# A change to a kernel

A Trainium2 kernel in Tile for eight cores. Each change is traced through the code before it is run; then its result is given, and at the end why.

## The inputs

From the reference program:

~~~python
kernel_name = 'mk_flamingo_gated_d1_seqx_r2_9a1a53'
~~~

The reference program's inputs, by name, type and shape, before any split over the cores:

~~~text
x: bfloat16 [8, 512, 512]
ctx_1024: bfloat16 [8, 512, 512]
g_xattn: bfloat16 [1]
g_ffn: bfloat16 [1]
L0_xattn_w_sim: bfloat16 [1536]
L0_xattn_b_sim: bfloat16 [1]
L0_xattn_W_qv: bfloat16 [2048, 512]
L0_xattn_b_qv: bfloat16 [512]
L0_ffn_Wq: bfloat16 [512, 512]
L0_ffn_Wk: bfloat16 [512, 512]
L0_ffn_Ws: bfloat16 [512, 40]
L0_ffn_Wd: bfloat16 [512, 40]
L0_ffn_Wv: bfloat16 [5, 512, 64]
L0_ffn_Wo: bfloat16 [5, 64, 512]
~~~

## The kernel

This version passes the check below. Parts that the changes do not touch are left out, as marked.

~~~python
import concourse.bass as bass
import concourse.tile as tile
from concourse import mybir
from concourse.libnrt import get_dma_mask_from_physical, logical_to_physical_core_id, PhysicalAddress
from concourse.masks import make_identity
BF = mybir.dt.bfloat16
F32 = mybir.dt.float32
ALU = mybir.AluOpType
ACTF = mybir.ActivationFunctionType
AX = mybir.AxisListType
ENG = mybir.EngineType
NT, D, H, E_, DH = 4, 512, 8, 5, 64
SHIFT = 35.0
R_LO, R_HI = 4e-31, 1e26
GROUPS = ((0,), (1,), (2,), (3,))
HALF, TREE, PARTS = (2, 3), (0, 1, 2, 3), (3,)
ORDER = """
H20 H21 H22 H00 H01 X22 LA2 LG2 H02 X20 H10 H11 XN2 LA0 TR2 H12 LG0 XT2 XN0 X21 XV2 TR0 H30 LA1 H31
XC2 XT0 GL2:A LG1 GT2 XN1 H32 TR1 K2 X23 XT1 KE2:A LA3 VM2 VG2 Q0 XV1 LG3 QE0:A XN3 XV0 XC1 GL1:V
@late XC0 GL0:A S02 GT0 VF2:G TR3 VG1 VG0 Q1 XT3 K3 E02 QE1:A KE3:A VM1 S12 E12 XV3 VF1:G S13 XC3 K0
GL3:V VM0 GT3 VF0:G E13 S03 K1 KE0:A S10 VG3 E03 KE1:A VM3 S00 E10 VF3:V Q2 S11 Q3 E00 QE2:A E11
S201 S01 PV11 E201 PV10 QE3:V RS11 E01 MO11:G RS10 MO10:G AN11:V S210 AN10:V S200 E210 PV01 PG11
PG10 CR1:V PO10 PV00 E200 S211 RS01 RS00 MO01:V MO00:G S310 AN00:V AN01:A PV20 CR0:G E211 PO01 CS0
RS20 CF0 S300 PG00 E310 PG01 CS1 PO00 E300 PV21 CF1 RS21 MO20:G AN20:A AN21:A S301 S311 MO21:G PO11
E301 GD0 OA0 CT0:A PO20 PG21 PG20 PO21 PV30 OB0 RS30 FN0 MO30:G OA1 CR2:G E311 SD0 AN30:A CT1:A GD1
CS2 PO30 PG30 CF2 OB1 FN1 PV31 RS31 AN31:A OA2 SD1 CT2:A CR3:V GD2 MO31:G OB2 OA30 PO31 PG31 OA31
CT3:A FN2 OB30 CS3 CF3 FN30 OB31 FN31 SD2 GD3 SD3
"""
def input_shard_spec():
    b = ("core_a", "core_b", "hbm")
    return {"x": (b, None, None), "ctx_1024": (b, None, None)}
def kernel(tc, ins, outs):
    nc = tc.nc
# ... lines 34 to 41 left out
    ):
        early = tc.sbuf_pool(name="early", bufs=1)
        ep = early.__enter__()
        x_sb = ep.tile([128, NT, D], BF, name="x_sb")
        c_sb = ep.tile([128, NT, D], BF, name="c_sb")
        x_v = x[0].rearrange("(p n) d -> p n d", n=NT)
        c_v = ctx[0].rearrange("(p n) d -> p n d", n=NT)
        wrow = ep.tile([12, 128], BF, name="wrow")
        bqb = ep.tile([128, D], BF, name="bqb")
        gg = cp.tile([128, 2], BF, name="gg")
# ... lines 52 to 57 left out
        wqv = ep.tile([128, 4, NT, D], BF, name="wqv")
# ... lines 59 to 64 left out
        wv = cp.tile([128, NT, 400], BF, name="wv")
# ... lines 66 to 72 left out
        wqk = cp.tile([128, 2, NT, D], BF, name="wqk")
        nc.sync.dma_start(wqk[:, 0], ins["L0_ffn_Wq"].rearrange("(c p) d -> p c d", p=128))
        nc.sync.dma_start(wqk[:, 1], ins["L0_ffn_Wk"].rearrange("(c p) d -> p c d", p=128))
        wo = cp.tile([128, 3, D], BF, name="wo")
# ... lines 77 to 79 left out
        warm = cp.tile([128, D], BF, name="warm")
        idf = cp.tile([128, 128], F32, name="idf")
        ident = cp.tile([128, 128], BF, name="ident")
        ones_r = cp.tile([1, 128], F32, name="ones_r")
        ones_b = cp.tile([128, 128], BF, name="ones_b")
        v_sb = cp.tile([128, NT, H, 65], BF, name="v_sb")
        mhalf = cp.tile([128, 1], F32, name="mhalf")
        nshift = cp.tile([128, 1], F32, name="nshift")
        dummy = cp.tile([128, 1], F32, name="dummy")
        wcol = cp.tile([128, 12], F32, name="wcol")
        w1b = cp.tile([128, 4], BF, name="w1b")
        e_sb = ep.tile([128, NT, D], BF, name="e_sb")
        eT = ep.tile([128, NT, D], BF, name="eT")
        cT = ep.tile([128, NT, D], BF, name="cT")
        epT = ep.tile([128, NT, D], BF, name="epT")
        tg = cp.tile([128, 2], F32, name="tg")
        tbq = ep.tile([128, D], F32, name="tbq")
        w1s = ep.tile([128, NT, D], BF, name="w1s")
        w4s = ep.tile([128, NT, D], BF, name="w4s")
        w14 = w4s
        nm = cp.tile([128, NT], F32, name="nm")
        pT = ep.tile([128, NT, NT, 128], BF, name="pT")
        hqT = cT
        ehT = epT
        x2 = cp.tile([128, NT, D], F32, name="x2")
        xnT = cp.tile([128, NT, 4, 128], BF, name="xnT")
        qk = cp.tile([128, NT, 2, 4, 128], BF, name="qk")
        mask_o = cp.tile([128, NT, H, E_, 2], BF, name="mask_o")
        fin = cp.tile([128, NT, D], BF, name="fin")
        rsall = cp.tile([128, NT, H], F32, name="rsall")
        flag = cp.tile([1, len(GROUPS)], mybir.dt.int32, name="flag")
        pTx = cp.tile([128, NT, NT, H, 128], BF, name="pTx")
        def sl(it):
            return slice(it * 128, (it + 1) * 128)
        with tc.manual_schedule(engines={ENG.PE, ENG.Activation, ENG.DVE, ENG.Pool}):
# ... lines 115 to 123 left out
            def warmup(n):
                for _ in range(n):
                    nc.tensor.matmul(wm[:], warm[:, 0:128], warm[:])
            wm = psa.tile([128, D], F32, name="wm", tag="a")
            warmup(9)
            def bn(src):
                st = sp.tile([128, 6], F32, name="st")
                nc.vector.bn_stats(st[:], src)
                return st
            def rstd(mv, n):
                rs = sp.tile([128, n], F32, name="rs")
                nc.gpsimd.tensor_scalar(rs[:], mv[:, :, 1], 1e-5, None, ALU.add)
                nc.gpsimd.tensor_tensor(rs[:], rs[:], mhalf[:, 0:1].to_broadcast([128, n]), ALU.pow)
                return rs
            def aggr(st):
                mv = sp.tile([128, 1, 2], F32, name="mv")
                nc.vector.bn_aggr(mv[:, 0], st[:])
                return mv[:, 0], rstd(mv, 1)
            def apply(it, mv, rs):
                n = it % 2
                nc.vector.tensor_scalar(
                    e_sb[:, it, :], x_sb[:, it, :], mv[:, n, 0:1], rs[:, n : n + 1], ALU.subtract, ALU.mult
                )
            mva = sp.tile([128, 2, 2], F32, name="mva")
            mvb = sp.tile([128, 2, 2], F32, name="mvb")
# ... lines 149 to 162 left out
            with tc.psum_pool(name="psE", bufs=4) as psE:
                wm = psE.tile([128, D], F32, name="wm2", tag="s")
                for it in range(NT):
                    tag, pool = ("t", pst) if it < 2 else ("a", psa)
                    pt = pool.tile([128, 4, 128], BF, name="ptc", tag=tag)
# ... lines 168 to 172 left out
                wps = psE.tile([128, 12], BF, name="wps", tag="s")
# ... lines 174 to 178 left out
                def sim_tile(it, cs):
                    if cs[0] == 0:
                        st_ = psE.tile([128, D], F32, name="sim", tag="s")
                        sims.append(st_)
                    for c in cs:
                        nc.tensor.matmul(sims[it][:], epT[:, c, sl(it)], cT[:, c, :], start=c == 0, stop=c == NT - 1)
                pts = []
                for c in range(NT):
                    tag, pool = ("t", pst) if c < 2 else ("a", psa)
                    pt = pool.tile([128, NT, 128], BF, name="pte", tag=tag)
# ... lines 189 to 206 left out
                for c in range(NT):
                    nc.gpsimd.tensor_scalar(w1s[:, c, :], wqv[:, 0, c, :], tg[:, 0:1], None, ALU.mult)
                nc.gpsimd.tensor_scalar(tbq[:], bqb[:], tg[:, 0:1], None, ALU.mult)
                for it in range(NT):
                    nc.gpsimd.tensor_tensor(x2[:, it, :], x_sb[:, it, :], tbq[:], ALU.add)
                e1 = psa.tile([128, NT], F32, name="e1", tag="a")
                for it in range(NT):
# ... lines 214 to 217 left out
                wm = psa.tile([128, D], F32, name="wm", tag="a")
                ps, ss, rcs, dgs = {}, {}, {}, {}
                def mx(it):
                    nc.vector.tensor_reduce(nm[:, it : it + 1], sims[it][:], AX.X, ALU.max, negate=True)
                def ex(it):
                    ps[it] = wp.tile([128, D], BF, name="p", bufs=4)
                    ss[it] = sp.tile([128, 1], F32, name="s")
                    nc.scalar.activation(ps[it][:], sims[it][:], ACTF.Exp, bias=nm[:, it : it + 1], accum_out=ss[it][:])
                def rc(it):
                    rcs[it] = sp.tile([128, 1], F32, name="r")
                    nc.vector.reciprocal(rcs[it][:], ss[it][:])
                def dg(it):
                    dgs[it] = wp.tile([128, 128], BF, name="dg")
                    nc.vector.tensor_scalar(dgs[it][:], ident[:], rcs[it][:], None, ALU.mult)
                def ptr(it):
                    tag, pool = ("t", pst) if it < 2 else ("s", psE)
                    pt = pool.tile([128, 4, 128], F32, name="ptp", tag=tag)
                    for c in range(4):
                        nc.tensor.matmul(pt[:, c, :], ps[it][:, c * 128 : (c + 1) * 128], dgs[it][:])
                    return pt
# ... lines 238 to 253 left out
                z = cp.tile([128, NT], F32, name="z")
                nc.vector.tensor_tensor(z[:], e1[:], nm[:], ALU.subtract)
                rc(3)
                zm = cp.tile([128, 1], F32, name="zm")
                nc.vector.tensor_reduce(zm[:], z[:], AX.X, ALU.max)
                dg(3)
                zr = psa.tile([1, 128], F32, name="zr", tag="a")
# ... lines 261 to 264 left out
                zx = cp.tile([1, 1], F32, name="zx")
                nc.vector.tensor_reduce(zx[:], zr[:], AX.X, ALU.max, negate=True)
                zb = psa.tile([128, 1], F32, name="zb", tag="a")
                nc.tensor.matmul(zb[:], ones_r[:], zx[:])
                nc.vector.tensor_copy(pT[:, 3], pt3[:])
                nz = cp.tile([128, 1], F32, name="nz")
                nc.vector.tensor_copy(nz[:], zb[:])
                u = cp.tile([128, NT], BF, name="u")
                nc.scalar.activation(u[:], z[:], ACTF.Exp, bias=nz[:])
                def hq_mm(dc, hf):
                    hs = slice(hf * 256, hf * 256 + 256)
                    hq = psE.tile([128, 2, 128], F32, name="hq", tag="s")
                    for jt in range(NT):
                        nc.tensor.matmul(
                            hq[:], c_sb[:, jt, dc * 128 : (dc + 1) * 128], pT[:, 2 * hf : 2 * hf + 2, jt, :],
                            start=jt == 0, stop=jt == NT - 1,
                        )
                    nc.scalar.activation(
                        hqT[:, dc, hs], hq[:].rearrange("p a b -> p (a b)"), ACTF.Identity, scale=tg[:, 0:1]
                    )
                def eh(dc, hf):
                    hs = slice(hf * 256, hf * 256 + 256)
                    nc.vector.tensor_tensor(ehT[:, dc, hs], eT[:, dc, hs], hqT[:, dc, hs], ALU.mult)
                hq_mm(0, 0)
                hq_mm(1, 0)
                hb = psa.tile([128, 5], F32, name="hb", tag="a")
                for it in range(NT):
                    nc.tensor.matmul(hb[:, 4:5], ones_b[:], u[:, it : it + 1], start=it == 0, stop=it == NT - 1)
                for dc in range(NT):
                    for it in range(NT):
                        nc.tensor.matmul(
# ... lines 296 to 298 left out
                rt = cp.tile([128, 1], F32, name="rt")
                nc.vector.reciprocal(rt[:], hb[:, 4:5])
                hcb = cp.tile([128, NT], F32, name="hcb")
                nc.vector.tensor_scalar(hcb[:], hb[:, 0:4], rt[:], tg[:, 0:1], ALU.mult, ALU.mult)
                hq_mm(2, 0)
                eh(0, 0)
                eh(1, 0)
                hq_mm(3, 0)
                for c in (2, 3, 0, 1):
                    nc.vector.tensor_scalar(w4s[:, c, :], wqv[:, 3, c, :], hcb[:, c : c + 1], None, ALU.mult)
                    if c >= 2:
                        nc.gpsimd.tensor_tensor(w14[:, c, :], w4s[:, c, :], w1s[:, c, :], ALU.add)
                eh(2, 0)
                eh(3, 0)
                for c in (0, 1):
                    nc.vector.tensor_tensor(w14[:, c, :], w4s[:, c, :], w1s[:, c, :], ALU.add)
                for dc in range(NT):
                    hq_mm(dc, 1)
                    eh(dc, 1)
                nc.scalar.activation(tg[:, 1:2], gg[:, 1:2], ACTF.Tanh)
            with tc.psum_pool(name="pss", bufs=2) as pss:
                hcqs, xns, lns, xvs, gls, wves, prs, pss_, pds = {}, {}, {}, {}, {}, {}, {}, {}, {}
                grp = {0: (0, 0, 2), 1: (0, 1, 2), 2: (2, 0, 1), 3: (3, 0, 1)}
                def copy(e, dst, src):
                    if e == "A":
                        nc.scalar.copy(dst, src)
                    else:
                        nc.vector.tensor_copy(dst, src)
                def vg(e):
                    return nc.vector if e == "V" else nc.gpsimd
                def u_H(it, gi, e):
                    src, w = ((hqT, wqv[:, 1]), (ehT, wqv[:, 2]), (eT, w14))[gi]
                    if gi == 0:
                        hcqs[it] = psa.tile([128, D], F32, name="hcq", tag="a")
                    for c in range(NT):
                        nc.tensor.matmul(
                            hcqs[it][:], src[:, c, sl(it)], w[:, c, :], start=gi == 0 and c == 0, stop=gi == 2 and c == NT - 1
                        )
                def u_X2(it, _, e):
                    nc.vector.tensor_tensor(x2[:, it, :], hcqs[it][:], x2[:, it, :], ALU.add)
                def u_LA(it, _, e):
                    st = bn(x2[:, it, :])
                    mv = sp.tile([128, 1, 2], F32, name="mv")
                    nc.vector.bn_aggr(mv[:, 0], st[:])
                    nb = sp.tile([128, 1], F32, name="nb")
                    nc.vector.tensor_scalar(nb[:], mv[:, 0, 0:1], -1.0, None, ALU.mult)
                    lns[it] = mv, nb
                def u_LG(it, _, e):
                    mv, nb = lns[it]
                    rs = rstd(mv, 1)
                    nc.gpsimd.tensor_tensor(nb[:], nb[:], rs[:], ALU.mult)
                    lns[it] = nb, rs
                def u_XN(it, _, e):
                    nb, rs = lns[it]
                    xns[it] = wp.tile([128, D], BF, name="xn", bufs=4)
                    nc.scalar.activation(xns[it][:], x2[:, it, :], ACTF.Identity, bias=nb[:], scale=rs[:])
                def u_TR(it, _, e):
                    pss_["tr", it] = pt = pst.tile([128, 4, 128], BF, name="ptx", tag="t")
                    for c in range(4):
                        nc.tensor.transpose(pt[:, c, :], xns[it][:, c * 128 : (c + 1) * 128], ident[:])
                def u_XT(it, _, e):
                    nc.scalar.copy(xnT[:, it], pss_["tr", it][:])
                def u_XV(it, _, e):
                    pss_["xv", it] = pv = pst.tile([128, 400], F32, name="pv", tag="t")
                    for c in range(NT):
                        nc.tensor.matmul(pv[:], xnT[:, it, c, :], wv[:, c, :], start=c == 0, stop=c == NT - 1)
                def gl_of(it):
                    g, n, ng = grp[it]
                    if g not in gls:
                        gls[g] = (
                            wp.tile([128, ng, 16, E_], F32, name="gl", tag=f"gl{ng}"),
                            wp.tile([128, ng, 8, E_], F32, name="th", tag=f"th{ng}"),
                        )
                    return gls[g][0][:, n], gls[g][1][:, n]
                def u_XC(it, _, e):
                    pv = pss_["xv", it]
                    gl, th = gl_of(it)
                    xvs[it] = wp.tile([128, 320], BF, name="xv", bufs=4)
                    nc.scalar.copy(xvs[it][:], pv[:, 0:320])
                    nc.scalar.activation(th, pv[:, 320:360].rearrange("p (g e) -> p g e", e=E_), ACTF.Tanh, scale=0.5)
                def u_GL(it, _, e):
                    gl, th = gl_of(it)
                    copy(e or "V", gl, pss_["xv", it][:, 320:400].rearrange("p (g e) -> p g e", e=E_))
                def u_GT(g, _, e):
                    gl, th = gls[g]
                    ng = grp[g][2]
                    m1 = wp.tile([128, ng, 16], F32, name="m1", tag=f"m1{ng}")
                    nc.vector.tensor_reduce(m1[:], gl[:], AX.X, ALU.max)
                    nc.gpsimd.tensor_scalar(th[:], th[:], 0.5, 0.5, ALU.mult, ALU.add)
                    eq = wp.tile([128, ng, 16, E_], F32, name="eq", tag=f"eq{ng}")
# ... lines 389 to 392 left out
                    m2 = wp.tile([128, ng, 16], F32, name="m2", tag=f"m2{ng}")
                    nc.vector.tensor_reduce(m2[:], eq[:], AX.X, ALU.max)
                    mk = wp.tile([128, ng, 8, E_], F32, name="mk", tag=f"mk{ng}")
# ... lines 396 to 398 left out
                    wves[g] = wve = wp.tile([128, 8 * ng, E_, 2], BF, name="wve", tag=f"wve{ng}")
# ... lines 400 to 405 left out
                    for n in range(ng):
                        nc.vector.tensor_tensor(
                            mask_o[:, g + n],
                            gl[:, n, 8:16, :].unsqueeze(3).to_broadcast([128, 8, E_, 2]),
                            m2[:, n, 8:16].unsqueeze(2).unsqueeze(3).to_broadcast([128, 8, E_, 2]),
                            ALU.is_ge,
                        )
                def vprod(eng, it, lo, hi):
                    if it not in prs:
                        prs[it] = wp.tile([128, E_, 8, DH], BF, name="pr")
                    ne = hi - lo
                    wve, h0 = wves[grp[it][0]], grp[it][1] * 8
                    eng.tensor_tensor(
                        prs[it][:, lo:hi].rearrange("p e h (a b) -> p e h a b", b=2),
                        xvs[it][:, lo * 64 : hi * 64].rearrange("p (e a b) -> p e a b", e=ne, b=2).unsqueeze(2).to_broadcast([128, ne, 8, 32, 2]),
                        wve[:, h0 : h0 + 8, lo:hi, :].rearrange("p h e b -> p e h b").unsqueeze(3).to_broadcast([128, ne, 8, 32, 2]),
                        ALU.mult,
                    )
                def u_VG(it, _, e):
                    vprod(nc.gpsimd, it, 4, 5)
                def u_VM(it, _, e):
                    vprod(nc.vector, it, 0, 4)
                    pr = prs[it]
                    nc.vector.tensor_tensor(pr[:, 0:2], pr[:, 0:2], pr[:, 2:4], ALU.add)
                    nc.vector.tensor_tensor(pr[:, 0], pr[:, 0], pr[:, 1], ALU.add)
                def u_VF(it, _, e):
                    vg(e).tensor_tensor(v_sb[:, it, :, 0:64], prs[it][:, 0], prs[it][:, 4], ALU.add)
                def qk_mm(it, a):
                    pss_["qk"[a], it] = pq = pst.tile([128, 4, 128], F32, name="pq", tag="t")
                    for hp in range(4):
                        for c in range(NT):
                            nc.tensor.matmul(
                                pq[:, hp, :], wqk[:, a, c, hp * 128 : (hp + 1) * 128], xnT[:, it, c, :],
                                start=c == 0, stop=c == NT - 1,
                            )
                def u_Q(it, _, e):
                    qk_mm(it, 0)
                def u_K(it, _, e):
                    qk_mm(it, 1)
                def u_QE(it, _, e):
                    copy(e, qk[:, it, 0], pss_["q", it][:])
                def u_KE(it, _, e):
                    copy(e, qk[:, it, 1], pss_["k", it][:])
                pTv = pTx[:].rearrange("p i j (hp par) n -> p i j par hp n", par=2)
                pTh = pTx[:].rearrange("p i j h n -> p i (j h n)").rearrange("p i (a j h n) -> p i a j h n", a=2, j=NT, h=4)
                def prob(it, jt, h):
                    return pTh[:, it, h // 4, jt, h % 4, :] if it in HALF else pTx[:, it, jt, h, :]
                def u_S(it, j, e, jp=None):
                    pss_["s", it, j, jp] = sc = pss.tile([128, 2, 4, 128], F32, name="sc", tag="sc")
                    if jp is None:
                        todo = [(sc[:, par, hp, :], j, hp, par) for hp in range(4) for par in range(2)]
                    else:
                        todo = [
                            (sc[:, par, 2 * q + n, :], 2 * jp + q, 2 * j + n, par)
                            for q in range(2) for n in range(2) for par in range(2)
                        ]
                    for o, jt, hp, par in todo:
                        ps_ = slice(par * 64, par * 64 + 64)
                        nc.tensor.matmul(o, qk[ps_, jt, 1, hp, :], qk[ps_, it, 0, hp, :])
                def u_E(it, j, e, jp=None):
                    if jp is None:
                        dst = pTv[:, it, j]
                    else:
                        dst = pTh[:, it, j, 2 * jp : 2 * jp + 2].rearrange("p j (hp par) n -> p par (j hp) n", par=2)
                    nc.scalar.activation(dst, pss_["s", it, j, jp][:], ACTF.Exp, bias=nshift[:], scale=0.125)
                ats, cts = {}, {}
                def u_PV(it, a, e):
                    if it not in ats:
                        ats[it] = (
                            lp.tile([128, H, DH], BF, name=f"an{it}"),
                            lp.tile([128, H, E_, 2], BF, name=f"mo{it}"),
                            lp.tile([128, H, E_, DH], BF, name=f"po{it}"),
                        )
                    h0 = 4 * a
                    pss_["av", it, a] = av = psa.tile([128, 4, 65], F32, name="av", tag="a")
                    for h in range(4):
                        for jt in range(NT):
                            nc.tensor.matmul(
                                av[:, h, :], prob(it, jt, h0 + h), v_sb[:, jt, h0 + h, :],
                                start=jt == 0, stop=jt == NT - 1,
                            )
                def rs_of(it, a):
                    return rsall[:, it, 4 * a : 4 * a + 4].unsqueeze(2)
                def u_RS(it, a, e):
                    nc.vector.reciprocal(rs_of(it, a), pss_["av", it, a][:, :, 64:65])
                def u_AN(it, a, e):
                    copy(e, ats[it][0][:, 4 * a : 4 * a + 4, :], pss_["av", it, a][:, :, 0:64])
                def u_MO(it, a, e):
                    h0 = 4 * a
                    vg(e).tensor_tensor(
                        ats[it][1][:, h0 : h0 + 4], mask_o[:, it, h0 : h0 + 4],
                        rs_of(it, a).unsqueeze(2).to_broadcast([128, 4, E_, 2]), ALU.mult,
                    )
                def omul(eng, it, a, lo, hi):
                    an, mo, po = ats[it]
                    h0, ne = 4 * a, hi - lo
                    eng.tensor_tensor(
                        po[:, h0 : h0 + 4, lo:hi, :].rearrange("p h e (a b) -> p h e a b", b=2),
                        an[:, h0 : h0 + 4, :].rearrange("p h (a b) -> p h a b", b=2).unsqueeze(2).to_broadcast([128, 4, ne, 32, 2]),
                        mo[:, h0 : h0 + 4, lo:hi, :].unsqueeze(3).to_broadcast([128, 4, ne, 32, 2]),
                        ALU.mult,
                    )
                    if it in TREE:
                        eng.tensor_tensor(
                            po[:, h0 : h0 + 2, lo:hi], po[:, h0 : h0 + 2, lo:hi], po[:, h0 + 2 : h0 + 4, lo:hi], ALU.add
                        )
                def u_PG(it, a, e):
                    omul(vg(e), it, a, 4, 5)
                def u_PO(it, a, e):
                    omul(nc.vector, it, a, 0, 4)
                def u_OA(it, part, e):
                    pf = ats[it][2][:].rearrange("p h e k -> p h (e k)")
                    half = [0, 1] if it in TREE else [0, 1, 2, 3]
                    hl = half + [h + 4 for h in half]
                    if it in PARTS:
                        todo = hl[: len(half)] if part == 0 else hl[len(half) :]
                    else:
                        todo = hl
                    if part == 0:
                        pss_["oa", it] = pst.tile([128, 3, 128], F32, name="pct", tag="t")
                    pt = pss_["oa", it]
                    if it in PARTS and part == 0:
                        nc.tensor.matmul(pt[:].rearrange("p a b -> p (a b)"), warm[:, 0:128], warm[:, 0:384], start=True, stop=False)
                    for ch in (2, 0, 1):
                        w = 64 if ch == 2 else 128
                        for h in todo:
                            nc.tensor.matmul(
                                pt[0:w, ch, :], pf[:, h, ch * 128 : ch * 128 + w], ident[:],
                                start=h == hl[0] and it not in PARTS, stop=h == hl[-1] and (ch == 1 or it not in PARTS),
                            )
                def u_CT(it, _, e):
                    pt = pss_["oa", it]
                    if it not in cts:
                        cts[it] = lp.tile([128, 3, 128], BF, name=f"ct{it}")
                    copy(e, cts[it][:, 0:2, :], pt[:, 0:2, :])
                    copy(e, cts[it][0:64, 2, :], pt[0:64, 2, :])
                def cols(it, n):
                    return slice(n * 256, n * 256 + 256) if it == 3 else slice(0, D)
                def u_OB(it, n, e):
                    ct, cs = cts[it], cols(it, n)
                    pss_["ob", it, n] = fo = pst.tile([128, cs.stop - cs.start], F32, name="fo", tag="t")
                    nc.tensor.matmul(fo[:], ct[:, 0, :], wo[:, 0, cs], start=True, stop=False)
                    nc.tensor.matmul(fo[:], ct[:, 1, :], wo[:, 1, cs], start=False, stop=False)
                    nc.tensor.matmul(fo[:], ct[0:64, 2, :], wo[0:64, 2, cs], start=False, stop=True)
                def u_FN(it, n, e):
                    cs = cols(it, n)
                    nc.vector.scalar_tensor_tensor(
                        fin[:, it, cs], pss_["ob", it, n][:], tg[:, 1:2], x2[:, it, cs], ALU.mult, ALU.add
                    )
                oks = {}
                def u_CR(g, _, e):
                    ts = GROUPS[g]
                    oks[g] = okt = sp.tile([128, 2, len(ts) * H], BF, name="okt", tag=f"okt{g}", bufs=1)
                    rv = rsall[:, ts[0] : ts[-1] + 1, :].rearrange("p t h -> p (t h)")
                    vg(e).tensor_scalar(okt[:, 0], rv, R_LO, None, ALU.is_gt)
                    vg(e).tensor_scalar(okt[:, 1], rv, R_HI, None, ALU.is_lt)
                def u_CS(g, _, e):
                    okt = oks[g]
                    pss_["cs", g] = cnt = pst.tile([1, 2 * len(GROUPS[g]) * H], F32, name="cnt", tag="t")
                    nc.tensor.matmul(cnt[:], ones_b[:, 0:1], okt[:].rearrange("p a b -> p (a b)"))
                def u_CF(g, _, e):
                    with nc.allow_low_precision("exact small integer count"):
                        nc.vector.tensor_reduce(flag[:, g : g + 1], pss_["cs", g][:], AX.X, ALU.add)
                def exact(it):
                    for h in range(H):
                        hp, ps_ = h // 2, slice((h % 2) * 64, (h % 2) * 64 + 64)
                        sn = pst.tile([128, NT, 128], F32, name="sn", tag="t")
                        nc.tensor.matmul(sn[:], qk[ps_, it, 0, hp, :], qk[ps_, :, 1, hp, :])
                        snv = sn[:].rearrange("p a b -> p (a b)")
                        nmx = lp.tile([128, 1], F32, name="nmx")
                        nc.vector.tensor_reduce(nmx[:], snv, AX.X, ALU.max, negate=True)
                        nc.vector.tensor_scalar(nmx[:], nmx[:], 0.125, None, ALU.mult)
                        p = lp.tile([128, D], BF, name="pf")
                        nc.scalar.activation(p[:], snv, ACTF.Exp, bias=nmx[:], scale=0.125)
                        pt = pst.tile([128, 4, 128], BF, name="ptf", tag="t")
                        for c in range(4):
                            nc.tensor.transpose(pt[:, c, :], p[:, c * 128 : (c + 1) * 128], ident[:])
                        nc.scalar.copy(prob(it, slice(0, NT), h), pt[:])
                issued = []
                def u_GD(g, _, e):
                    n_all = 2 * H * 128 * len(GROUPS[g])
                    n_ok = nc.values_load(
                        flag[0:1, g : g + 1], engines=[ENG.PE, ENG.Activation, ENG.DVE], min_val=0, max_val=n_all
                    )
                    again = [t for t in issued if t[0] in REDO and t[1] in GROUPS[g]]
                    with tc.If(n_ok < n_all, preferred_fallthrough_block=False):
                        for it in GROUPS[g]:
                            exact(it)
                        for n, it, j, e in again:
                            units[n](it, j, "A" if e == "A" else "V")
                pieces = [(0, 0, D), (1, 0, D), (2, 0, D), (3, 0, 256), (3, 256, D)]
                o_v = out.rearrange("r (p n) d -> p r n d", n=NT)
                def send(its):
                    for arm in tc.SwitchCoreId([ENG.Pool, ENG.SP], n=256):
                        r = arm.logical % 8
                        base = arm.logical - r
                        dst = PhysicalAddress.from_phys(
                            logical_to_physical_core_id(base, arm.node_id_4), node_id=arm.node_id_4
                        )
                        if r == 0 and 0 in its:
                            cc.wait_entry_barrier(synchronizes=[stage[:]])
                        for n, (it, c0, c1) in enumerate(pieces):
                            if it not in its:
                                continue
                            if r:
                                mask = get_dma_mask_from_physical(arm.pa.phys, dst.phys)
                                cc.remote_dma(
                                    stage[:, r - 1, it, c0:c1], fin[:, it, c0:c1], remote_sem=cc.sems[n], pid=dst.pnc,
                                    routing_id=dst.rid, dma_engine_mask=mask,
                                )
                            else:
                                tot = 0
                                for k in range(1, 8):
                                    ph = logical_to_physical_core_id(base + k, arm.node_id_4)
                                    tot += bin(get_dma_mask_from_physical(ph, dst.phys)).count("1")
                                cc.wait_inc(cc.sems[n], tot, acquire=[stage[:, :, it, c0:c1]])
                                nc.sync.dma_start(o_v[:, 0, it, c0:c1], fin[:, it, c0:c1])
                                nc.sync.dma_start(o_v[:, 1:8, it, c0:c1], stage[:, :, it, c0:c1])
                REDO = ("PV", "RS", "AN", "MO", "PG", "PO", "OA", "CT", "OB", "FN")
                units = {
                    n: f for n, f in (
                        ("H", u_H), ("X2", u_X2), ("LA", u_LA), ("LG", u_LG), ("XN", u_XN), ("TR", u_TR), ("XT", u_XT),
                        ("XV", u_XV), ("XC", u_XC), ("GL", u_GL), ("GT", u_GT), ("VG", u_VG), ("VM", u_VM), ("VF", u_VF),
                        ("Q", u_Q), ("K", u_K), ("QE", u_QE), ("KE", u_KE), ("S", u_S), ("E", u_E), ("PV", u_PV),
                        ("RS", u_RS), ("AN", u_AN), ("MO", u_MO), ("PG", u_PG), ("PO", u_PO), ("OA", u_OA), ("CT", u_CT),
                        ("OB", u_OB), ("FN", u_FN), ("CR", u_CR), ("CS", u_CS), ("CF", u_CF), ("GD", u_GD),
                    )
                }
                late, to_send = None, []
                toks = ORDER.split()
                for k, tok in enumerate(toks):
                    if tok == "@late":
# ... lines 638 to 640 left out
                        stage = lp.tile([128, 7, NT, D], BF, name="stage")
                        cch = tc.collective(replica_groups=[list(range(8))], shared_outs=[stage[:]], sems=len(pieces))
                        cc = cch.__enter__()
                        continue
                    name, _, e = tok.partition(":")
                    n = "X2" if name[:2] == "X2" else name.rstrip("0123456789")
                    ix = [int(c) for c in name[len(n) :]] + [0]
                    if n == "SD":
                        to_send.append(ix[0])
                        if not (k + 1 < len(toks) and toks[k + 1].startswith("SD")):
                            send(to_send)
                            to_send = []
                        continue
                    more = (ix[2],) if n in ("S", "E") and len(ix) == 4 else ()
                    units[n](ix[0], ix[1], e, *more)
                    issued.append((n, ix[0], ix[1], e))
                cch.__exit__(None, None, None)
                late.__exit__(None, None, None)
~~~

## The check

Each version is built for the chip and then run in the instruction-level simulator with its race detector on. The run must end, and the outputs must be finite and agree with the reference within bounds. A version can fail by a data race, a semaphore race, a deadlock, NaN or inf, wrong values, a read of memory that it has not written, or a refusal by the build. The simulator fills memory that was never written with NaN and refuses most reads of bytes that still belong to an earlier tile. Tile gives a tile its slot at its first write; tiles of one tag take their slots in the order in which the code first writes them, while other ready work may be reordered; a deadlock over slots is found when the kernel is built. The race detector takes semaphore waits and drains, with what follows from them, as order. Queue order serves between TensorE's matmuls and transposes, except in the row-tile case below; on another engine it does not order a compute instruction's write after an earlier compute instruction's read, whatever the distance. It also counts as data races, when nothing orders them, two engines on one PSUM bank and 32-partition quadrant, reads included; two matmuls from different row tiles of one tiling mode into one bank and quadrant; and two Pool instructions in which different Q7 cores both read or both write the same 16 partitions, the cores being counted from each operand's start partition. A wait on an engine's compute instruction covers its earlier compute instructions. Most reads of SBUF or PSUM bytes last written under another tensor's name are refused, padding included.

## Change 1, to the kernel above

~~~diff
--- before.py
+++ after.py
@@ -13,18 +13,20 @@
 SHIFT = 35.0
 R_LO, R_HI = 4e-31, 1e26
 GROUPS = ((0,), (1,), (2,), (3,))
-HALF, TREE, PARTS = (2, 3), (0, 1, 2, 3), (3,)
+HALF, TREE, PARTS, VPOOL = (2, 3), (0, 1, 2, 3), (3,), (1,)
 ORDER = """
-H20 H21 H22 H00 H01 X22 LA2 LG2 H02 X20 H10 H11 XN2 LA0 TR2 H12 LG0 XT2 XN0 X21 XV2 TR0 H30 LA1 H31
-XC2 XT0 GL2:A LG1 GT2 XN1 H32 TR1 K2 X23 XT1 KE2:A LA3 VM2 VG2 Q0 XV1 LG3 QE0:A XN3 XV0 XC1 GL1:V
-@late XC0 GL0:A S02 GT0 VF2:G TR3 VG1 VG0 Q1 XT3 K3 E02 QE1:A KE3:A VM1 S12 E12 XV3 VF1:G S13 XC3 K0
-GL3:V VM0 GT3 VF0:G E13 S03 K1 KE0:A S10 VG3 E03 KE1:A VM3 S00 E10 VF3:V Q2 S11 Q3 E00 QE2:A E11
-S201 S01 PV11 E201 PV10 QE3:V RS11 E01 MO11:G RS10 MO10:G AN11:V S210 AN10:V S200 E210 PV01 PG11
-PG10 CR1:V PO10 PV00 E200 S211 RS01 RS00 MO01:V MO00:G S310 AN00:V AN01:A PV20 CR0:G E211 PO01 CS0
-RS20 CF0 S300 PG00 E310 PG01 CS1 PO00 E300 PV21 CF1 RS21 MO20:G AN20:A AN21:A S301 S311 MO21:G PO11
-E301 GD0 OA0 CT0:A PO20 PG21 PG20 PO21 PV30 OB0 RS30 FN0 MO30:G OA1 CR2:G E311 SD0 AN30:A CT1:A GD1
-CS2 PO30 PG30 CF2 OB1 FN1 PV31 RS31 AN31:A OA2 SD1 CT2:A CR3:V GD2 MO31:G OB2 OA30 PO31 PG31 OA31
-CT3:A FN2 OB30 CS3 CF3 FN30 OB31 FN31 SD2 GD3 SD3
+J2/a J3/a J1/s J0/t H00/s JE1:V H01 H10/s H02 JE0:V JE2:A JM1 JE3:A JM0 H20/a JM2 JM3 H21 X20 H22
+LB0 SQ0 X22 H11 LG0 XN0 H12 LB2 SQ2 X21 H30/a LG2 XN2 LB1 SQ1 H31 TR2/s XT2 LG1 H32 X23 XV2/a XN1
+XC2 GL2:A TR1/t TR0/s XT0 XT1 LB3 SQ3 K2/a XV0/t XV1/a XC0 GT2 GL0:A XC1 @late LG3 GL1:A Q0/s Q1/s
+QE0:A XN3 KE2:A K0/s QE1:A TR3/a VM2 KE0:A S02 VG2 GT0 VF2:G VG1 S10 XT3 E02 K3/a E10 XV3/t S00
+KE3:A S03 XC3 VM0 VM1 K1/t E00 VG0 E03 S12 GL3:V Q2/t GT3 KE1:V S11 E12 VG3 QE2:A S01 E11 E01 VM3
+Q3/t VF1:V S13 S201 VF0:G VF3:V PV01/a PV00/a E13 QE3:V E201 RS01 MO01:G S210 RS00 AN01:A MO00:G
+CR0:V AN00:A PO00 S211 PV10/t PV11/t E210 CS0/a RS10 S200 E211 RS11 S300 AN10:A PG01 CF0 PO01 MO10:G
+PO10 CR1:G CS1/a PV21/t E200 PG00 PV20/s E300 AN11:A RS21 PG10 CF1 OA0/a MO21:G RS20 MO11:V CR2:G
+AN21:A AN20:A PG11 CT0:A MO20:V GD0 S301 PG20 PO11 E301 PG21 S310 PO21 PO20 OB0/a S311 PV30/a FN0
+E310 RS30 OA1/s E311 CS2/s AN30:A CT1:A SD0 MO30:V GD1 OB1/a PV31/t PO30 CF2 FN1 RS31 OA2/t AN31:V
+CT2:A MO31:V PG30 SD1 GD2 PO31 OB2/t FN2 OA30/a PG31 OA31 CR3:G CT3:A CS3/t OB30/s CF3 FN30 OB31/s
+GD3 SD2 FN31 SD3
 """
 def input_shard_spec():
     b = ("core_a", "core_b", "hbm")
@@ -207,7 +209,7 @@
                 for c in range(NT):
                     nc.gpsimd.tensor_scalar(w1s[:, c, :], wqv[:, 0, c, :], tg[:, 0:1], None, ALU.mult)
                 nc.gpsimd.tensor_scalar(tbq[:], bqb[:], tg[:, 0:1], None, ALU.mult)
-                for it in range(NT):
+                for it in (0, 1):
                     nc.gpsimd.tensor_tensor(x2[:, it, :], x_sb[:, it, :], tbq[:], ALU.add)
                 e1 = psa.tile([128, NT], F32, name="e1", tag="a")
                 for it in range(NT):
@@ -271,22 +273,27 @@
                 nc.vector.tensor_copy(nz[:], zb[:])
                 u = cp.tile([128, NT], BF, name="u")
                 nc.scalar.activation(u[:], z[:], ACTF.Exp, bias=nz[:])
-                def hq_mm(dc, hf):
-                    hs = slice(hf * 256, hf * 256 + 256)
-                    hq = psE.tile([128, 2, 128], F32, name="hq", tag="s")
+                def hq_mm(hq, dc, hf):
                     for jt in range(NT):
                         nc.tensor.matmul(
                             hq[:], c_sb[:, jt, dc * 128 : (dc + 1) * 128], pT[:, 2 * hf : 2 * hf + 2, jt, :],
                             start=jt == 0, stop=jt == NT - 1,
                         )
-                    nc.scalar.activation(
-                        hqT[:, dc, hs], hq[:].rearrange("p a b -> p (a b)"), ACTF.Identity, scale=tg[:, 0:1]
-                    )
+                def hq_out(hq, dc, hf, e):
+                    dst, src = hqT[:, dc, hf * 256 : hf * 256 + 256], hq[:].rearrange("p a b -> p (a b)")
+                    if e == "A":
+                        nc.scalar.activation(dst, src, ACTF.Identity, scale=tg[:, 0:1])
+                    else:
+                        nc.vector.tensor_scalar(dst, src, tg[:, 0:1], None, ALU.mult)
+                def hq_first(dc):
+                    hq = psE.tile([128, 2, 128], F32, name="hq", tag="s")
+                    hq_mm(hq, dc, 0)
+                    hq_out(hq, dc, 0, "A")
                 def eh(dc, hf):
                     hs = slice(hf * 256, hf * 256 + 256)
                     nc.vector.tensor_tensor(ehT[:, dc, hs], eT[:, dc, hs], hqT[:, dc, hs], ALU.mult)
-                hq_mm(0, 0)
-                hq_mm(1, 0)
+                hq_first(0)
+                hq_first(1)
                 hb = psa.tile([128, 5], F32, name="hb", tag="a")
                 for it in range(NT):
                     nc.tensor.matmul(hb[:, 4:5], ones_b[:], u[:, it : it + 1], start=it == 0, stop=it == NT - 1)
@@ -300,10 +307,10 @@
                 nc.vector.reciprocal(rt[:], hb[:, 4:5])
                 hcb = cp.tile([128, NT], F32, name="hcb")
                 nc.vector.tensor_scalar(hcb[:], hb[:, 0:4], rt[:], tg[:, 0:1], ALU.mult, ALU.mult)
-                hq_mm(2, 0)
+                hq_first(2)
                 eh(0, 0)
                 eh(1, 0)
-                hq_mm(3, 0)
+                hq_first(3)
                 for c in (2, 3, 0, 1):
                     nc.vector.tensor_scalar(w4s[:, c, :], wqv[:, 3, c, :], hcb[:, c : c + 1], None, ALU.mult)
                     if c >= 2:
@@ -312,9 +319,8 @@
                 eh(3, 0)
                 for c in (0, 1):
                     nc.vector.tensor_tensor(w14[:, c, :], w4s[:, c, :], w1s[:, c, :], ALU.add)
-                for dc in range(NT):
-                    hq_mm(dc, 1)
-                    eh(dc, 1)
+                for it in (2, 3):
+                    nc.gpsimd.tensor_tensor(x2[:, it, :], x_sb[:, it, :], tbq[:], ALU.add)
                 nc.scalar.activation(tg[:, 1:2], gg[:, 1:2], ACTF.Tanh)
             with tc.psum_pool(name="pss", bufs=2) as pss:
                 hcqs, xns, lns, xvs, gls, wves, prs, pss_, pds = {}, {}, {}, {}, {}, {}, {}, {}, {}
@@ -324,42 +330,59 @@
                         nc.scalar.copy(dst, src)
                     else:
                         nc.vector.tensor_copy(dst, src)
+                def psum(tag, shape, dt, name):
+                    pool, tg_ = {"t": (pst, "t"), "a": (psa, "a"), "s": (pss, "sc")}[tag]
+                    return pool.tile(shape, dt, name=name, tag=tg_)
                 def vg(e):
                     return nc.vector if e == "V" else nc.gpsimd
-                def u_H(it, gi, e):
+                def u_J(dc, _, e, t):
+                    pss_["j", dc] = hq = psum(t, [128, 2, 128], F32, "hq")
+                    hq_mm(hq, dc, 1)
+                def u_JE(dc, _, e):
+                    hq_out(pss_["j", dc], dc, 1, e)
+                def u_JM(dc, _, e):
+                    eh(dc, 1)
+                def u_H(it, gi, e, t=None):
                     src, w = ((hqT, wqv[:, 1]), (ehT, wqv[:, 2]), (eT, w14))[gi]
                     if gi == 0:
-                        hcqs[it] = psa.tile([128, D], F32, name="hcq", tag="a")
+                        hcqs[it] = psum(t, [128, D], F32, "hcq")
                     for c in range(NT):
                         nc.tensor.matmul(
                             hcqs[it][:], src[:, c, sl(it)], w[:, c, :], start=gi == 0 and c == 0, stop=gi == 2 and c == NT - 1
                         )
                 def u_X2(it, _, e):
-                    nc.vector.tensor_tensor(x2[:, it, :], hcqs[it][:], x2[:, it, :], ALU.add)
-                def u_LA(it, _, e):
-                    st = bn(x2[:, it, :])
-                    mv = sp.tile([128, 1, 2], F32, name="mv")
-                    nc.vector.bn_aggr(mv[:, 0], st[:])
-                    nb = sp.tile([128, 1], F32, name="nb")
-                    nc.vector.tensor_scalar(nb[:], mv[:, 0, 0:1], -1.0, None, ALU.mult)
-                    lns[it] = mv, nb
+                    sm = sp.tile([128, 1], F32, name="sm")
+                    nc.vector.scalar_tensor_tensor(
+                        x2[:, it, :], hcqs[it][:], 0.0, x2[:, it, :], ALU.add, ALU.add, accum_out=sm[:]
+                    )
+                    lns[it] = sm
+                def u_LB(it, _, e):
+                    ng = sp.tile([128, 1], F32, name="ng")
+                    nc.gpsimd.tensor_scalar(ng[:], lns[it][:], -1.0 / D, None, ALU.mult)
+                    lns[it] = ng
+                def u_SQ(it, _, e):
+                    xns[it] = wp.tile([128, D], BF, name="xn", bufs=4)
+                    ss = sp.tile([128, 1], F32, name="ssq")
+                    nc.scalar.activation(xns[it][:], x2[:, it, :], ACTF.Square, bias=lns[it][:], accum_out=ss[:])
+                    lns[it] = lns[it], ss
                 def u_LG(it, _, e):
-                    mv, nb = lns[it]
-                    rs = rstd(mv, 1)
-                    nc.gpsimd.tensor_tensor(nb[:], nb[:], rs[:], ALU.mult)
-                    lns[it] = nb, rs
+                    ng, ss = lns[it]
+                    rs = sp.tile([128, 1], F32, name="rs2")
+                    nc.gpsimd.tensor_scalar(rs[:], ss[:], 1.0 / D, 1e-5, ALU.mult, ALU.add)
+                    nc.gpsimd.tensor_tensor(rs[:], rs[:], mhalf[:], ALU.pow)
+                    nc.gpsimd.tensor_tensor(ng[:], ng[:], rs[:], ALU.mult)
+                    lns[it] = ng, rs
                 def u_XN(it, _, e):
                     nb, rs = lns[it]
-                    xns[it] = wp.tile([128, D], BF, name="xn", bufs=4)
                     nc.scalar.activation(xns[it][:], x2[:, it, :], ACTF.Identity, bias=nb[:], scale=rs[:])
-                def u_TR(it, _, e):
-                    pss_["tr", it] = pt = pst.tile([128, 4, 128], BF, name="ptx", tag="t")
+                def u_TR(it, _, e, t):
+                    pss_["tr", it] = pt = psum(t, [128, 4, 128], BF, "ptx")
                     for c in range(4):
                         nc.tensor.transpose(pt[:, c, :], xns[it][:, c * 128 : (c + 1) * 128], ident[:])
                 def u_XT(it, _, e):
                     nc.scalar.copy(xnT[:, it], pss_["tr", it][:])
-                def u_XV(it, _, e):
-                    pss_["xv", it] = pv = pst.tile([128, 400], F32, name="pv", tag="t")
+                def u_XV(it, _, e, t):
+                    pss_["xv", it] = pv = psum(t, [128, 400], F32, "pv")
                     for c in range(NT):
                         nc.tensor.matmul(pv[:], xnT[:, it, c, :], wv[:, c, :], start=c == 0, stop=c == NT - 1)
                 def gl_of(it):
@@ -412,7 +435,7 @@
                         )
                 def vprod(eng, it, lo, hi):
                     if it not in prs:
-                        prs[it] = wp.tile([128, E_, 8, DH], BF, name="pr")
+                        prs[it] = wp.tile([128, E_, 8, DH], BF, name="pr", bufs=4)
                     ne = hi - lo
                     wve, h0 = wves[grp[it][0]], grp[it][1] * 8
                     eng.tensor_tensor(
@@ -422,26 +445,33 @@
                         ALU.mult,
                     )
                 def u_VG(it, _, e):
-                    vprod(nc.gpsimd, it, 4, 5)
+                    if it in VPOOL:
+                        vprod(nc.gpsimd, it, 3, 5)
+                        nc.gpsimd.tensor_tensor(prs[it][:, 4], prs[it][:, 3], prs[it][:, 4], ALU.add)
+                    else:
+                        vprod(nc.gpsimd, it, 4, 5)
                 def u_VM(it, _, e):
-                    vprod(nc.vector, it, 0, 4)
+                    vprod(nc.vector, it, 0, 3 if it in VPOOL else 4)
                     pr = prs[it]
-                    nc.vector.tensor_tensor(pr[:, 0:2], pr[:, 0:2], pr[:, 2:4], ALU.add)
+                    if it in VPOOL:
+                        nc.vector.tensor_tensor(pr[:, 1], pr[:, 1], pr[:, 2], ALU.add)
+                    else:
+                        nc.vector.tensor_tensor(pr[:, 0:2], pr[:, 0:2], pr[:, 2:4], ALU.add)
                     nc.vector.tensor_tensor(pr[:, 0], pr[:, 0], pr[:, 1], ALU.add)
                 def u_VF(it, _, e):
                     vg(e).tensor_tensor(v_sb[:, it, :, 0:64], prs[it][:, 0], prs[it][:, 4], ALU.add)
-                def qk_mm(it, a):
-                    pss_["qk"[a], it] = pq = pst.tile([128, 4, 128], F32, name="pq", tag="t")
+                def qk_mm(it, a, t):
+                    pss_["qk"[a], it] = pq = psum(t, [128, 4, 128], F32, "pq")
                     for hp in range(4):
                         for c in range(NT):
                             nc.tensor.matmul(
                                 pq[:, hp, :], wqk[:, a, c, hp * 128 : (hp + 1) * 128], xnT[:, it, c, :],
                                 start=c == 0, stop=c == NT - 1,
                             )
-                def u_Q(it, _, e):
-                    qk_mm(it, 0)
-                def u_K(it, _, e):
-                    qk_mm(it, 1)
+                def u_Q(it, _, e, t):
+                    qk_mm(it, 0, t)
+                def u_K(it, _, e, t):
+                    qk_mm(it, 1, t)
                 def u_QE(it, _, e):
                     copy(e, qk[:, it, 0], pss_["q", it][:])
                 def u_KE(it, _, e):
@@ -469,7 +499,7 @@
                         dst = pTh[:, it, j, 2 * jp : 2 * jp + 2].rearrange("p j (hp par) n -> p par (j hp) n", par=2)
                     nc.scalar.activation(dst, pss_["s", it, j, jp][:], ACTF.Exp, bias=nshift[:], scale=0.125)
                 ats, cts = {}, {}
-                def u_PV(it, a, e):
+                def u_PV(it, a, e, t):
                     if it not in ats:
                         ats[it] = (
                             lp.tile([128, H, DH], BF, name=f"an{it}"),
@@ -477,7 +507,7 @@
                             lp.tile([128, H, E_, DH], BF, name=f"po{it}"),
                         )
                     h0 = 4 * a
-                    pss_["av", it, a] = av = psa.tile([128, 4, 65], F32, name="av", tag="a")
+                    pss_["av", it, a] = av = psum(t, [128, 4, 65], F32, "av")
                     for h in range(4):
                         for jt in range(NT):
                             nc.tensor.matmul(
@@ -513,7 +543,7 @@
                     omul(vg(e), it, a, 4, 5)
                 def u_PO(it, a, e):
                     omul(nc.vector, it, a, 0, 4)
-                def u_OA(it, part, e):
+                def u_OA(it, part, e, t=None):
                     pf = ats[it][2][:].rearrange("p h e k -> p h (e k)")
                     half = [0, 1] if it in TREE else [0, 1, 2, 3]
                     hl = half + [h + 4 for h in half]
@@ -521,8 +551,8 @@
                         todo = hl[: len(half)] if part == 0 else hl[len(half) :]
                     else:
                         todo = hl
-                    if part == 0:
-                        pss_["oa", it] = pst.tile([128, 3, 128], F32, name="pct", tag="t")
+                    if part == 0 and t != "=":
+                        pss_["oa", it] = psum(t, [128, 3, 128], F32, "pct")
                     pt = pss_["oa", it]
                     if it in PARTS and part == 0:
                         nc.tensor.matmul(pt[:].rearrange("p a b -> p (a b)"), warm[:, 0:128], warm[:, 0:384], start=True, stop=False)
@@ -541,9 +571,11 @@
                     copy(e, cts[it][0:64, 2, :], pt[0:64, 2, :])
                 def cols(it, n):
                     return slice(n * 256, n * 256 + 256) if it == 3 else slice(0, D)
-                def u_OB(it, n, e):
+                def u_OB(it, n, e, t):
                     ct, cs = cts[it], cols(it, n)
-                    pss_["ob", it, n] = fo = pst.tile([128, cs.stop - cs.start], F32, name="fo", tag="t")
+                    if t != "=":
+                        pss_["ob", it, n] = psum(t, [128, cs.stop - cs.start], F32, "fo")
+                    fo = pss_["ob", it, n]
                     nc.tensor.matmul(fo[:], ct[:, 0, :], wo[:, 0, cs], start=True, stop=False)
                     nc.tensor.matmul(fo[:], ct[:, 1, :], wo[:, 1, cs], start=False, stop=False)
                     nc.tensor.matmul(fo[:], ct[0:64, 2, :], wo[0:64, 2, cs], start=False, stop=True)
@@ -559,9 +591,9 @@
                     rv = rsall[:, ts[0] : ts[-1] + 1, :].rearrange("p t h -> p (t h)")
                     vg(e).tensor_scalar(okt[:, 0], rv, R_LO, None, ALU.is_gt)
                     vg(e).tensor_scalar(okt[:, 1], rv, R_HI, None, ALU.is_lt)
-                def u_CS(g, _, e):
+                def u_CS(g, _, e, t):
                     okt = oks[g]
-                    pss_["cs", g] = cnt = pst.tile([1, 2 * len(GROUPS[g]) * H], F32, name="cnt", tag="t")
+                    pss_["cs", g] = cnt = psum(t, [1, 2 * len(GROUPS[g]) * H], F32, "cnt")
                     nc.tensor.matmul(cnt[:], ones_b[:, 0:1], okt[:].rearrange("p a b -> p (a b)"))
                 def u_CF(g, _, e):
                     with nc.allow_low_precision("exact small integer count"):
@@ -592,8 +624,10 @@
                         for it in GROUPS[g]:
                             exact(it)
                         for n, it, j, e in again:
-                            units[n](it, j, "A" if e == "A" else "V")
-                pieces = [(0, 0, D), (1, 0, D), (2, 0, D), (3, 0, 256), (3, 256, D)]
+                            reader = {"OA": ("CT", it, 0), "OB": ("FN", it, j)}.get(n)
+                            held = reader and reader not in [t[:3] for t in again]
+                            units[n](it, j, "A" if e == "A" else "V", *("=" if held else REDO[n]))
+                pieces = [(0, 0, D), (1, 0, D), (2, 0, 256), (2, 256, D), (3, 0, 256), (3, 256, D)]
                 o_v = out.rearrange("r (p n) d -> p r n d", n=NT)
                 def send(its):
                     for arm in tc.SwitchCoreId([ENG.Pool, ENG.SP], n=256):
@@ -621,10 +655,10 @@
                                 cc.wait_inc(cc.sems[n], tot, acquire=[stage[:, :, it, c0:c1]])
                                 nc.sync.dma_start(o_v[:, 0, it, c0:c1], fin[:, it, c0:c1])
                                 nc.sync.dma_start(o_v[:, 1:8, it, c0:c1], stage[:, :, it, c0:c1])
-                REDO = ("PV", "RS", "AN", "MO", "PG", "PO", "OA", "CT", "OB", "FN")
+                REDO = {n: () for n in ("RS", "AN", "MO", "PG", "PO", "CT", "FN")} | {"PV": "a", "OA": "t", "OB": "t"}
                 units = {
                     n: f for n, f in (
-                        ("H", u_H), ("X2", u_X2), ("LA", u_LA), ("LG", u_LG), ("XN", u_XN), ("TR", u_TR), ("XT", u_XT),
+                        ("J", u_J), ("JE", u_JE), ("JM", u_JM), ("H", u_H), ("X2", u_X2), ("LB", u_LB), ("SQ", u_SQ), ("LG", u_LG), ("XN", u_XN), ("TR", u_TR), ("XT", u_XT),
                         ("XV", u_XV), ("XC", u_XC), ("GL", u_GL), ("GT", u_GT), ("VG", u_VG), ("VM", u_VM), ("VF", u_VF),
                         ("Q", u_Q), ("K", u_K), ("QE", u_QE), ("KE", u_KE), ("S", u_S), ("E", u_E), ("PV", u_PV),
                         ("RS", u_RS), ("AN", u_AN), ("MO", u_MO), ("PG", u_PG), ("PO", u_PO), ("OA", u_OA), ("CT", u_CT),
@@ -642,6 +676,7 @@
                         cch = tc.collective(replica_groups=[list(range(8))], shared_outs=[stage[:]], sems=len(pieces))
                         cc = cch.__enter__()
                         continue
+                    tok, _, tag = tok.partition("/")
                     name, _, e = tok.partition(":")
                     n = "X2" if name[:2] == "X2" else name.rstrip("0123456789")
                     ix = [int(c) for c in name[len(n) :]] + [0]
@@ -651,7 +686,7 @@
                             send(to_send)
                             to_send = []
                         continue
-                    more = (ix[2],) if n in ("S", "E") and len(ix) == 4 else ()
+                    more = (tag,) if tag else (ix[2],) if n in ("S", "E") and len(ix) == 4 else ()
                     units[n](ix[0], ix[1], e, *more)
                     issued.append((n, ix[0], ix[1], e))
                 cch.__exit__(None, None, None)
~~~

### Trace

1. Hunks in order.
 - Constants: `VPOOL = (1,)` and a new `ORDER` whose tokens may end in `/t`, `/a` or `/s`.
 - `x2` initialisation is split into tiles (0, 1) early and (2, 3) later, on Pool.
 - `hq_mm` is split into `hq_mm`, `hq_out` and `hq_first`. The `hf = 1` half becomes units J, JE and JM.
 - `psum(tag, ...)` picks `pst`/"t", `psa`/"a" or `pss`/"sc".
 - `u_X2` gains `accum_out`. LA becomes LB and SQ, and LG and XN are rewritten (`sp` names sm, ng, ssq, rs2).
 - `pr` gets `bufs=4`. For it=1, VG covers e 3..5 and VM covers 0..3.
 - OA and OB gain `"="`. The redo loop passes tags.
 - `pieces` grows from 5 to 6. The parser strips the tag.

2. Parser. `J2/a` splits into `tok="J2"`, `tag="a"`, calling `u_J(2, 0, "", "a")`. `S201` has no tag and `len(ix) == 4`, so it passes `jp=1`. `OA31` passes no tag, and `part == 0` is false, so it reuses the tile. `SQ0` strips to `SQ`, and `X20` takes the X2 branch. `@late` is tested before the split. Every J, TR, XV, Q, K, PV and CS token carries a tag, as does every OB and every part-0 OA. Each H with `gi == 0` does too. Arities agree.

3. Are JE and JM in time for H? H00, H01, H10 and H11 read columns 0..255, written by `hq_first` and `eh(dc, 0)`. H20 reads `hqT` columns 256..383. JE1, JE0, JE2 and JE3 all stand before `H20/a`. H21 reads `ehT` there, and JM1, JM0, JM2, JM3 stand before it. H22 reads `w14`, written before the pool. X22 and X23 read `x2[:, 2]` and `x2[:, 3]`, written by Pool before `pss` opens. Each X2 follows its three H units. Values are present.

4. Slots of "sc" (2 buffers, stated). The sequence is J1, H00, H10, TR2, TR0, Q0, Q1, K0, S02, S10, S00, S03, S12, S11, S01, S13, S201, S210, S211, S200, S300, PV20, S301, S310, S311, OA1, CS2, OB30, OB31. Each needs the readers of the one two back.
 - First trips: H10 needs JE1, which is before it. TR2 needs X20, before. TR0 needs X21, before.
 - Middle: S02 needs QE1 and S10 needs KE0, both before. S00 needs E02, before. S13 needs E11, before. PV20 needs E200, immediately ahead. S310 needs RS20 and AN20, both before.
 - Last: OA1 needs E310, CS2 needs E311, OB30 needs CT1, OB31 needs CF2. All are earlier.
 No cycle arises.

5. Slots of "a" and "t". Their buffer counts are in left-out lines, so two each is the cautious reading.
 - "a": J2, J3, H20, H30, XV2, K2, XV1, TR3, K3, PV01, PV00, CS0, CS1, OA0, OB0, PV30, OB1, OA30. H20 needs JE2; H30 needs JE3; XV2 needs X22; K2 needs X23; XV1 needs XC2 and GL2; TR3 needs XC1 and GL1; K3 needs KE2; PV01 needs XT3; CS0 needs AN01; OA0 needs CF0; OB0 needs CF1; PV30 needs CT0; OB1 needs FN0; OA30 needs AN30. All precede.
 - "t": J0, TR1, XV0, XV3, K1, Q2, Q3, PV10, PV11, PV21, PV31, OA2, OB2, CS3. XV3 needs XT1, K1 needs GL0, Q2 needs GL3, Q3 needs KE1, PV10 needs QE2, PV21 needs AN10, OB2 needs AN31, CS3 needs CT2. All precede.

6. Does the guarded branch find its slots? `exact` takes "t" twice per head, and the redo takes "a" for PV and "t" for OA and OB. At GD0 the last "t" tiles PV11 and PV21 have had AN11 and AN21, and "a" holds CS1 and OA0, with CF1 and CT0 done. At GD1, CS2 is live in "sc", which the branch does not allocate. At GD2, PV31 and OA2 are read already. At GD3, OB31 in "sc" still awaits FN31. Could it be reallocated and orphaned? `reader` is `("FN", 3, 1)`, absent from `again`, so `held` sends `"="` and the matmuls rewrite the same tile with `start=True`. OB30's reader FN30 is in `again`, so it gets a fresh "t" tile and FN30 reads that. For non-tagged units `REDO[n]` is `()`, adding no argument. The branch is consistent.

7. Attention order. PV01 needs E00, E01, E02 and E03 and VF0 to VF3; all stand earlier. PV10 follows E13. PV21 (a=1, half layout) follows E210 and E211, and PV20 follows E201 and E200. PV30 follows E300 and E301, PV31 follows E310 and E311. OA0 follows PO00, PO01, PG00 and PG01. OA30 follows PO30 and PG30, and OA31 follows PO31 and PG31. MO and AN precede each PO and PG (PO10 directly after `MO10:G`, with AN10 earlier). Each CR follows both RS, each CS its CR, each GD its CF.

8. Normalisation. `sm[:]` receives the sum of `(hcq + 0) + x2`, with one PSUM input and one SBUF input, within the one-PSUM-input limit of the Trainium skill's PSUM page. LB gives `-mean`. SQ squares `x2 - mean` and sums into `ssq`. LG forms `(ssq/D + 1e-5)^-0.5` and `-mean*rs`. XN applies `rs*x2 - mean*rs`. The algebra is right. Does SQ's scrap in `xns` survive? XN rewrites the whole tile before TR reads. The builder accepting `accum_out` here is not printed; the ScalarE form is used in `ex`, and the Trainium skill's VectorE page describes accumulator outputs in general. That leaves a residual doubt.

9. `sp` slots. X20's `sm` is read by LB0 before X22 writes the next; LB2 precedes X21, LB1 precedes X23. For ng: LB0 to XN0, LB2 to XN2, LB1 to XN1, then LB3, without overlap. ssq and rs2 likewise never have two live. Any buffer count serves.

10. The value product for it=1: VG1 writes e 3 and 4 and leaves 3+4 in index 4. VM1 writes 0, 1, 2, adds 2 into 1, then 1 into 0. VF1 adds index 0 and 4: all five terms once. Ranges of the two engines, 3..4 and 0..2, are disjoint. Pool's operands all start at partition 0, so each core stays on its own 16 partitions. Could `ne=2` on Pool be illegal? The weight operand has dims e, h, a (step 0), b; DVE ran the same instruction form with `ne=4`. GT0 precedes both (u_GT is partly left out). `pr` is 5,120 bytes; four slots hold 20 KiB, modest growth, and visible totals are far from the limit.

11. Early pool. `@late` follows H32 and X23, the last users of `wqv`, `eT`, `hqT` and `w14`. SD2 now sends two pieces; `sems=len(pieces)` gives six, and `enumerate(pieces)` indexes them identically on both sides. `fin[:, 2]` is written by FN2 before SD2, and FN31 stands before SD3.

12. Weighing: no deadlock, missing write or race came out. The riskiest new access is the OB31 tile held across GD3, closed by `held` passing `"="`. Residual doubt lies in the builder's acceptance of `accum_out` on `scalar_tensor_tensor` and of the four-dimension Pool operand, where a fault would be a refusal. The forecast is a pass.

Verdict before the run: it passes the check (chance of passing: 82 in 100).

### Result

The version passed the check.

## Why change 1 passed

A near version deadlocked:

~~~text
concourse.bass_interp.DeadlockException: Deadlock detected!
Tile pr_922 (needed by I-923, InstTensorTensor from kernel.py::433) is waiting for a slot of tag 'pr' (without tag= or offset=, a tile's tag is its name) of pool 'work' (bufs=2); all of that tag's slots are held by pr_783, pr_844.
If the tiles on a line above must be live at the same time, raise bufs= for their tag or give some of them another tag.
Core 0, ins I-937, InstTensorTensor from kernel.py::451 deadlocked waiting for instruction I-936, InstTensorTensor from kernel.py::433 to complete in instruction I-937
[cut]
~~~

From that version to this one (the hunks that bear on the fault; 6 others are left out):

~~~diff
--- before.py
+++ after.py
@@ -428,5 +436,5 @@
                 def vprod(eng, it, lo, hi):
                     if it not in prs:
-                        prs[it] = wp.tile([128, E_, 8, DH], BF, name="pr")
+                        prs[it] = wp.tile([128, E_, 8, DH], BF, name="pr", bufs=4)
                     ne = hi - lo
                     wve, h0 = wves[grp[it][0]], grp[it][1] * 8
~~~

The weakest place is the `pr` ring. `u_VG` and `u_VM` first write `prs[it]`; the last reader is `u_VF`. In the new `ORDER` the first writes come as VM2, VG1, VM0, VG3. VF2 precedes VG1, so two slots serve the first three tiles. VG3 then needs a slot that only VF1 or VF0 can free, and `VM3 Q3/t VF1:V S13 S201 VF0:G` puts both after VG3.

The near version had `prs[it] = wp.tile([128, E_, 8, DH], BF, name="pr")`. Its message says `pr_922` waits for a slot of `work` (bufs=2), held by `pr_783` and `pr_844`, likely those of tiles 1 and 0. The near version's `ORDER` is not printed. In the new `ORDER` above, VF0 is behind VG3 on Pool and VF1 behind VM3 on DVE. VM3 writes the same tile as VG3, so with two slots neither VF0 nor VF1 could run.

`bufs=4` gives each of the four tiles its own slot, and the guarded redo allocates none. The rule, from the message: tiles live at once need that many slots. The earlier kernel's `ORDER` has VF2, VF1 and VF0 all before `VG3`, which protected the same line there.

On a chip. No chip run of this version is shown, and a pass in the simulator leaves that open.

The trace in hindsight. The pass was forecast without the ring that mattered. Steps 4 and 5 walk the PSUM tags, but step 10 treats `pr` only as space: 5 × 8 × 64 × 2 = 5,120 bytes, four slots 20 KiB, which recounts. No step lists the order VM2, VG1, VM0, VG3 against VF1 and VF0, so step 12's "no deadlock" rests on less than it claims.

Step 4 is false in "E200, immediately ahead": the code has `E200 PG00 PV20/s`, with PG00 between; the order still holds. Step 11 is false in counting X23 among the last users of `wqv`, `eT`, `hqT` and `w14`: `u_X2` touches only `hcqs`, `x2` and `sm`. H32 makes the last read among those four, and `@late` does follow it.

Step 5 rests on a guess of two buffers, the counts being left out, and the lines of `u_GT` on which step 10 leans are partly left out. The pass settles step 12's doubt about what the builder accepts.

To carry over. When a new issue order moves the last readers of a rotating tile past the first write of a later one, count how many tiles of that tag are live there against its `bufs`, in SBUF pools as well as PSUM.
